# A change to a kernel

A Trainium2 kernel in raw Bass. Each change is traced through the code before it is run; then its result is given, and at the end why.

## The inputs

From the reference program:

~~~python
kernel_name = 'mk_recurrent_d1_jaxref_r8_2f2a8e'
~~~

The reference program's inputs, by name, type and shape:

~~~text
L0_attn_hidden_states: float32 [4, 256, 512]
L0_attn_W_in: float32 [2048, 512]
L0_attn_conv_w: float32 [1024, 4]
L0_attn_conv_b: float32 [1024]
L0_attn_Wx: float32 [64, 1024]
L0_attn_dt_ln_w: float32 [32]
L0_attn_b_ln_w: float32 [16]
L0_attn_c_ln_w: float32 [16]
L0_attn_Wdt: float32 [1024, 32]
L0_attn_dt_bias: float32 [1024]
L0_attn_A: float32 [1024, 16]
L0_attn_D_param: float32 [1024]
L0_attn_W_out: float32 [512, 1024]
L0_ffn_gate_w: float32 [8, 512]
L0_ffn_gate_b: float32 [8]
L0_ffn_expert_w: float32 [8, 512, 512]
L0_ffn_expert_b: float32 [8, 512]
~~~

## The kernel

This version passes the check below. Parts that the changes do not touch are left out, as marked.

~~~python
import concourse.bass as bass
from concourse import mybir
from contextlib import ExitStack
F32 = mybir.dt.float32
U32 = mybir.dt.uint32
ALU = mybir.AluOpType
ACT = mybir.ActivationFunctionType
AX = mybir.AxisListType
P = 128
BATCHES, STEPS, HID = 4, 256, 512
CHAN, STATES, TAPS, RANK = 1024, 16, 4, 32
SSM = RANK + 2 * STATES
EXPERTS = 8
TOKENS = BATCHES * STEPS
TT = TOKENS // P
TB = STEPS // P
KT = HID // P
JT = CHAN // P
UNITS = BATCHES * JT
NC = 4
CH = STATES // NC
CW = NC * STEPS
CHUNKS = UNITS * CH
GJ = 4
GW = TB * CHAN // GJ
ETILES = TT + EXPERTS - 1
SLOTS = ETILES * P
LN_EPS, RMS_EPS = 1e-5, 1e-6
PAIRS = UNITS // 2
BP = JT // 2
R_STATE, R_U, R_DELTA, R_YD = 6, 12, 4, 16
C_ID, C_TRI, C_ONE = 0, P, 2 * P
C_GRP = 3 * P
C_IOTA = C_GRP + SSM
C_IOTA8 = C_IOTA + EXPERTS
C_STEP = C_IOTA8 + EXPERTS
C_TILE = C_STEP + EXPERTS
C_MASK = C_TILE + ETILES
C_ALL = C_MASK + EXPERTS * TT
V_TAP, V_CB, V_DTB, V_D, V_A = 0, TAPS, TAPS + 1, TAPS + 2, TAPS + 3
V_ALL = V_A + STATES
SUM = 2
U_AT = ((), (2, 4, 9, 20), (0, 3, 6, 19), (3, 15, 17, 18))
G_AT = ((3, 4), (6, 8, 11, 19), (1, 4, 10, 18), (4, 6, 13, 17))
X_AT = (0, 23, 22, 22)
SILU_AT = (6, 23, 21, 21)
E_AT = (13, 15, 18, 21, 25, 27, 30, 31, 34, 39, 42, 45, 48, 52, 56)
O_AT = ((60, 65, 74, 75), (84, 87, 90, 101), (107, 113, 119, 121))
GATHER_AT, SILU_ROWS_AT = (58, 79, 100), (62, 85, 105)
LAST_O_AT = (116, 125)
AFTER = dict(TA=1, UA=2, UC=2, GA=1, XA=1, EV=1, BA=1, OM=2,
             XS=1, XM=1, XR=2, XP=2, XN=3)
BEFORE = dict(D=7, DX=6, DE=5, DP=5, DM=3)
XT_BEFORE, Y_AFTER, B_AFTER = 2, 1, 2
ROUTE_AT = (3, 3, 4, 4)
SCATTER_AT, SCATTER_EVERY = 5, 1
FIRST = ("XM", "XS", "UA", "FG", "OL", "E", "DP", "T", "XN", "G", "UC", "OM", "XR", "XP", "D", "XT", "X",
         "CH", "B", "LG", "U", "BL", "RT", "RO", "TA", "DE", "RP", "OF", "GA", "SC", "OA", "O", "DX", "SU",
         "OP", "LN", "XA", "Y", "BA", "BE", "DM", "EV", "OQ")
LAST = CHUNKS + SUM + Y_AFTER + 2
def timetable():
    at = {q: [] for q in range(-1, LAST + 1)}
    def put(q, *task):
        at[q].append(task)
    at[-1] = [("LN", 0), ("LN", 1), ("T", 0), ("T", 1), ("TA", 0), ("TA", 1), ("LN", 2), ("LN", 3), ("LN", 4),
              ("U", 0), ("UA", 0), ("UC", 0), ("U", 1), ("UA", 1), ("UC", 1), ("SU", 0), ("LN", 5),
              ("U", 2), ("UA", 2), ("UC", 2), ("SU", 1), ("U", 3), ("UA", 3), ("UC", 3), ("SU", 2), ("SU", 3),
              ("G", 0, 0), ("GA", 0, 0), ("LN", 6), ("LN", 7), ("X", 0), ("XS", 0), ("XM", 0), ("XR", 0),
              ("T", 2), ("XP", 0), ("TA", 2), ("XN", 0),
              ("D", 0), ("DX", 0), ("DE", 0), ("DP", 0), ("T", 3), ("LG", 0), ("LG", 1), ("DM", 0)]
    at[0] = [("TA", 3), ("G", 0, 1), ("T", 4), ("TA", 4), ("GA", 0, 1), ("T", 5), ("TA", 5),
             ("LG", 2), ("T", 6), ("TA", 6), ("T", 7), ("TA", 7), ("LG", 3), ("LG", 4)]
    at[1] = [("LG", 5)]
    at[2] = [("LG", 6), ("LG", 7)]
    for i in range(UNITS):
        put(CH * (i + 1) + SUM - 1 + Y_AFTER, "Y", i)
    for p in range(PAIRS):
        base = 2 * CH * p
        if p:
            for stage, steps in BEFORE.items():
                put(base - steps, stage, p)
        if p < PAIRS - 1:
            put(base + 2 * CH + SUM + B_AFTER, "B", p)
            put(base + 2 * CH + SUM + B_AFTER + AFTER["BA"], "BA", p)
    for b in range(BATCHES):
        base = max(b - 1, 0) * CH * JT
        for n, r in enumerate(U_AT[b]):
            p = BP * b + n
            put(base + r, "U", p)
            put(base + r + AFTER["UA"], "UA", p)
            put(base + r + AFTER["UC"], "UC", p)
        for n, r in enumerate(G_AT[b]):
            g = GJ - len(G_AT[b]) + n
            put(base + r, "G", b, g)
            put(base + r + AFTER["GA"], "GA", b, g)
        if b:
            for n in range(BP):
                put(base + SILU_AT[b], "SU", BP * b + n)
            put(base + X_AT[b], "X", b)
            for stage in ("XS", "XM", "XR", "XP", "XN"):
                put(base + X_AT[b] + AFTER[stage], stage, b)
        put(base + SILU_AT[b], "SG", b)
    for q, stage in zip(ROUTE_AT, ("CH", "RT", "RO", "RP")):
        put(q, stage)
    for n in range(TT):
# ... lines 106 to 133 left out
TIMES = timetable()
PLAN = [(q, TIMES[q]) for q in range(-1, LAST + 1)]
ORDER = [t for _, ts in PLAN for t in ts]
PE_KINDS = ("T", "U", "X", "XM", "D", "G", "RT", "XT", "E", "B", "O", "OP")
JOBS = [t for t in ORDER if t[0] in PE_KINDS]
BANK, BEFORE_IN_BANK, _had = {}, {}, [None, None]
for _t in JOBS:
    _b = 1 - BANK[("OP", 0)] if ("OP", 0) in BANK else len(BANK) % 2
    BANK[_t], BEFORE_IN_BANK[_t], _had[_b] = _b, _had[_b], _t
def ordinal(task):
    return [t for t in ORDER if t[0] == task[0]].index(task)
def ssm_moe_program(nc, x, w_u, w_g, chan, w_x, w_dt, norm_w, gate_b, gate_w, exp_w, exp_b, w_out, consts, out):
    xs = nc.dram_tensor("tokens_by_expert", (SLOTS, HID), F32, kind="Internal").ap()
    ys = nc.dram_tensor("expert_rows", (SLOTS, HID), F32, kind="Internal").ap()
    bc = nc.dram_tensor("bc_by_state", (BATCHES, 2 * STATES * STEPS), F32, kind="Internal").ap()
    ctx = ExitStack()
    with ctx:
        def sb(name, shape, dt=F32):
            return ctx.enter_context(nc.sbuf_tensor(name, shape, dt))
        def pb(name, shape):
            return ctx.enter_context(nc.psum_tensor(name, shape, F32))
        def sem(name):
            return ctx.enter_context(nc.semaphore(name))
        cst = sb("cst", [P, C_ALL])
        ident = cst[:, C_ID:C_ID + P]
        ch = sb("ch", [P, JT, V_ALL])
        rw = sb("rw", [P, EXPERTS])
        lnw = sb("lnw", [SSM, 1])
        wu = sb("wu", [P, JT, KT, P])
        wg = sb("wg", [P, KT, CHAN])
        wx = sb("wx", [P, JT, SSM])
        wdt = sb("wdt", [RANK, CHAN])
        gw = sb("gw", [P, KT, EXPERTS])
        shared = sb("shared", [P, TT * HID])
        xn = shared[:, :].rearrange("p (t h) -> p t h", t=TT)
        ew = shared[:, :].rearrange("p (s k h) -> p s k h", s=2, k=KT)
        wo = shared[:, :].rearrange("p (j h) -> p j h", j=JT)
        xnt = sb("xnt", [P, KT, TOKENS])
        ur = sb("ur", [P, R_U, STEPS])
        dl = sb("dl", [P, R_DELTA, STEPS])
        spx = sb("spx", [P, 2 * STEPS])
        ud = sb("ud", [P, 2, STEPS])
        st = sb("st", [P, R_STATE, CW])
        bb = sb("bb", [P, STATES * STEPS])
        cb = sb("cb", [P, STATES * STEPS])
        gt = sb("gt", [P, 2, TB, CHAN])
        ygt = sb("ygt", [P, 2, TB, P])
        yd = sb("yd", [P, R_YD, STEPS])
        xg = sb("xg", [P, 2, HID])
        xgt = sb("xgt", [P, KT, P])
        ebr = sb("ebr", [P, 2, HID])
        yr = sb("yr", [P, 2, HID])
        fg = sb("fg", [P, TB, HID])
        xr = sb("xr", [P, TB, HID])
        stats = sb("stats", [P, TT, 6])
        mv = sb("mv", [P, TT, 2])
        rstd = sb("rstd", [P, TT])
        half = sb("half", [P, 4])
        sq = sb("sq", [SSM, STEPS])[:, :]
        nt = sb("nt", [SSM, STEPS])
        NE = EXPERTS * TT
        at, scratch = 0, {}
        for name, size in (("eq", NE), ("cnt", 2 * NE), ("tot", NE), ("inc", NE), ("lg", NE), ("oneh", NE),
                           ("s8", 8 * EXPERTS), ("big", ETILES * EXPERTS)):
            scratch[name] = fg[:, :, :].rearrange("p t h -> p (t h)")[:, at:at + size]
            at += size
        eq, cnt, tot, inc, lg, oneh, big = (scratch[n] for n in ("eq", "cnt", "tot", "inc", "lg", "oneh", "big"))
        s8 = scratch["s8"].rearrange("p (a e) -> p a e", e=EXPERTS)
        slot = sb("slot", [P, TT], U32)
        ek = sb("ek", [P, ETILES], U32)
        dA = [pb(f"dA{s}", [P, CW]) for s in range(2)]
        wp = pb("wp", [P, 2 * STEPS])
# ... lines 206 to 215 left out
        l_xg = [sem(f"l_xg{s}") for s in range(2)]
        l_e = [sem(f"l_e{s}") for s in range(2)]
        l_xr = [sem(f"l_xr{t}") for t in range(TB)]
        l_fg = [sem(f"l_fg{t}") for t in range(TT)]
        s_zero, s_bc, s_scat = sem("s_zero"), sem("s_bc"), sem("s_scat")
        s_ys = [sem(f"s_ys{s}") for s in range(2)]
        s_out = [sem(f"s_out{t}") for t in range(TB)]
        exp_done, wb_done, scan_done, cm_done, nsum_done = (sem(n) for n in (
            "exp_done", "wb_done", "scan_done", "cm_done", "nsum_done"))
        filled = {n: sem(f"filled_{n}") for n in PE_KINDS + ("LG", "BL", "OQ", "OL")}
        freed = {n: sem(f"freed_{n}") for n in PE_KINDS[:-1] + ("LG", "BL")}
        cleared, zeroed, const_half = sem("cleared"), sem("zeroed"), sem("const_half")
# ... lines 228 to 238 left out
        def state(q):
            return st[:, q % R_STATE, :].rearrange("p (n t) -> p n t", n=NC)
        def bank(task):
            return mp[BANK[task]]
        def pair(ring, p, size):
            at = 2 * p % size
            return ring[:, at:at + 2, :].rearrange("p u t -> p (u t)")
        last_pair = wp[:, 0:STEPS], dA[0][:, 0:STEPS]
        def rows_of(b, tt):
            return fg[:, tt, :] if b < 2 else gt[:, 0, b - 2, tt * HID:(tt + 1) * HID]
        @block.sync
        def _(sp):
            def x_tile(t):
                return x[t * P:(t + 1) * P, :]
# ... lines 253 to 262 left out
            def store_bc(b):
                sp.wait_ge(freed["XM"], b + 1)
                sp.dma_start(bc[b].rearrange("(s t) -> s t", t=STEPS), nt[RANK:SSM, :]).then_inc(s_bc, 16)
            def load_bc(b, c, which):
                sp.wait_ge(s_bc, 16 * (b + 1))
                last = CH * JT * b - CH + c
                if which == 0:
                    if b:
                        sp.wait_ge(wb_done, last + 1)
                    src = bc[b, c * CW:(c + 1) * CW]
                    sp.dma_start(bb[:, c * CW:(c + 1) * CW], src.partition_broadcast(P)).then_inc(l_b[c], 16)
                else:
                    if b:
                        sp.wait_ge(cm_done, last + 1)
                    src = bc[b, (CH + c) * CW:(CH + c + 1) * CW]
                    sp.dma_start(cb[:, c * CW:(c + 1) * CW], src.partition_broadcast(P)).then_inc(l_c[c], 16)
            def load_expert_tokens(k):
                if k == 0:
                    sp.wait_ge(s_scat, 16 * TT)
                if k >= 2:
                    sp.wait_ge(filled["XT"], k - 1)
                sp.dma_start(xg[:, k % 2, :], xs[k * P:(k + 1) * P, :]).then_inc(l_xg[k % 2], 16)
            def load_expert_weights(k):
                s = k % 2
                if k == 0:
                    sp.wait_ge(s_scat, 16 * TT)
                    sp.wait_ge(freed["T"], TT)
                if k >= 2:
                    sp.wait_ge(filled["E"], k - 1)
                    sp.wait_ge(freed["E"], k - 1)
                e = sp.value_load(ek[0:1, k:k + 1], min_val=0, max_val=EXPERTS - 1)
                sp.dma_start(ew[:, s, :, :], exp_w[bass.ds(e, 1), :, :, :].rearrange("o p k h -> (o p) k h")).then_inc(l_e[s], 16)
                sp.dma_start(ebr[:, s, :], exp_b[bass.ds(e, 1), :].broadcast_to([P, HID])).then_inc(l_e[s], 16)
            def store_expert_tile(k):
                sp.wait_ge(freed["E"], k + 1)
                sp.dma_start(ys[k * P:(k + 1) * P, :], yr[:, k % 2, :]).then_inc(s_ys[k % 2], 16)
            def load_residual(b, tt):
                if b:
                    sp.wait_ge(s_out[tt], 16 * b)
                else:
                    sp.wait_ge(s_zero, 16)
                sp.dma_start(xr[:, tt, :], x_tile(TB * b + tt)).then_inc(l_xr[tt], 16)
            store_bc(0)
            for c in range(CH):
                load_bc(0, c, 0)
            for c in range(CH):
                load_bc(0, c, 1)
            for q, tasks in PLAN[1:]:
                b, r = divmod(q, CH * JT)
                if b + 1 < BATCHES and r >= 28:
                    load_bc(b + 1, r - 28, 0)
                if 1 <= b < BATCHES and r < CH:
                    load_bc(b, r, 1)
                for t in tasks:
# ... lines 317 to 321 left out
                    if t == ("SC", TT - 1):
                        sp.wait_ge(routed, 1)
                        for k in range(2):
                            load_expert_tokens(k)
                            load_expert_weights(k)
                    if t[0] == "XA" and t[1] + 2 < ETILES:
                        load_expert_tokens(t[1] + 2)
                    if t[0] == "EV":
                        store_expert_tile(t[1])
                        if t[1] + 2 < ETILES:
# ... lines 332 to 353 left out
        def _(pool):
            pool.memset(half[:, :], -0.5).then_inc(const_half, 1)
            pool.wait_ge(const_half, 1)
            for q, tasks in PLAN:
# ... lines 358 to 363 left out
                for t in tasks:
# ... lines 365 to 368 left out
                    if t == ("LN", 5):
                        pool.wait_ge(zeroed, 1)
                        pool.dma_start(xs.rearrange("(k p) h -> p k h", p=P),
                                       xr[:, 0:1, :].broadcast_to([P, ETILES, HID])).then_inc(s_zero, 16)
                    if t[0] == "DP":
                        p = t[1]
                        pool.wait_ge(spl_done, p + 1)
                        pool.wait_ge(freed["D"], p + 1)
                        d = pair(dl, p, R_DELTA)
                        nc.gpsimd.tensor_tensor(d, d, spx[:, :], ALU.add).then_inc(delta_done, 1)
                    if t[0] == "SC":
                        if t[1] == 0:
# ... lines 381 to 385 left out
                    if t[0] == "FG":
                        b = t[1]
                        if b == 0:
                            pool.wait_ge(s_ys[0], 16 * ((ETILES + 1) // 2))
                            pool.wait_ge(s_ys[1], 16 * (ETILES // 2))
                        if b == 1:
                            pool.wait_ge(out_done, TB * b)
# ... lines 393 to 399 left out
                    if t[0] == "OA":
                        _, b, tt = t
                        pool.wait_ge(freed["O"], 2 * (TB * b + tt + 1))
                        pool.wait_ge(l_xr[tt], 16 * (b + 1))
                        nc.gpsimd.tensor_tensor(xr[:, tt, :], xr[:, tt, :], rows_of(b, tt), ALU.add).then_inc(out_done, 1)
                    if t[0] == "OF":
                        pool.wait_ge(tail_mul, 1)
                        pool.wait_ge(l_xr[0], 16 * BATCHES)
                        nc.gpsimd.tensor_tensor(xr[:, 0, :], xr[:, 0, :], rows_of(BATCHES - 1, 0), ALU.add).then_inc(out_done, 1)
        @block.scalar
        def _(act):
            act.dma_start(cst[:, :], consts).then_inc(l_cst, 16)
            act.dma_start(ch[:, :, :], chan).then_inc(l_ch, 16)
            act.dma_start(wx[:, :, :], w_x).then_inc(l_wx, 16)
            act.dma_start(lnw[:, :], norm_w).then_inc(l_lnw, 16)
            act.dma_start(wdt[:, :], w_dt).then_inc(l_wdt, 16)
            act.dma_start(gw[:, :, :], gate_w).then_inc(l_gw, 16)
            act.dma_start(rw[:, :], gate_b.broadcast_to([P, EXPERTS])).then_inc(l_rw, 16)
            nc.scalar.preload_act_table_set("silu_and_others")
            act.wait_ge(l_ch, 16)
            def exps(q):
# ... lines 421 to 428 left out
                for n in range(NC):
                    at = V_A + NC * c + n
                    last = nc.scalar.activation(dA[q % 2][:, n * STEPS + 1:(n + 1) * STEPS], dl[:, i % R_DELTA, 1:STEPS],
                                                ACT.Exp, scale=ch[:, j, at:at + 1])
                last.then_inc(exp_done, 1)
            def skip(i):
                act.wait_ge(silu_u, i // 2 + 1)
                if i >= 2:
                    act.wait_ge(nsum_done, CH * (i - 2) + 1)
                j = i % JT
                nc.scalar.activation(ud[:, i % 2, :], ur[:, i % R_U, :], ACT.Copy,
                                     scale=ch[:, j, V_D:V_D + 1]).then_inc(ud_done, 1)
            def table(name):
                nc.scalar.preload_act_table_set(name)
            silus = ("SU", "SG", "SF")
            for q, tasks in PLAN:
                if 0 <= q < CHUNKS:
                    if q == 0:
                        exps(0)
                        skip(0)
                    if q + 1 < CHUNKS:
                        exps(q + 1)
                        if (q + 1) % CH == 0:
                            skip((q + 1) // CH)
                for at, t in enumerate(tasks):
                    n = ordinal(t)
                    if q >= 0 and t[0] in silus and (not at or tasks[at - 1][0] not in silus):
                        table("silu_and_others")
                    job = {"TA": "T", "UA": "U", "XS": "X", "GA": "G", "XA": "XT", "BA": "B", "DX": "D"}.get(t[0])
                    if job:
                        act.wait_ge(filled[job], n + 1)
                        m = bank((job,) + t[1:])
                    if t[0] == "TA":
                        nc.scalar.activation(xnt[:, :, t[1] * P:(t[1] + 1) * P],
                                             m[:, 0:KT * P].rearrange("p (k c) -> p k c", k=KT), ACT.Copy
                                             ).then_inc(freed["T"], 1)
                    if t[0] == "UA":
                        p = t[1]
                        if p >= R_U // 2:
                            before = p - R_U // 2
                            act.wait_ge(w_done, before + 1)
                            act.wait_ge(ud_done, 2 * before + 2)
                            act.wait_ge(filled["X"], before // BP + 1)
                        for h in range(2):
                            j = (2 * p + h) % JT
                            last = nc.scalar.activation(ur[:, (2 * p + h) % R_U, :], m[:, h * STEPS:(h + 1) * STEPS],
                                                        ACT.Identity, scale=ch[:, j, TAPS - 1:TAPS],
                                                        bias=ch[:, j, V_CB:V_CB + 1])
                        last.then_inc(ua_done, 1)
                    if t[0] == "XS":
                        b = t[1]
                        if b >= 1:
                            act.wait_ge(freed["XM"], b)
                            act.wait_ge(filled["D"], BP * b)
                            act.wait_ge(s_bc, 16 * b)
                        nc.scalar.activation(sq[:, :], m[0:SSM, 0:STEPS], ACT.Square).then_inc(sq_done, 1)
                        nc.scalar.activation(nt[:, :], m[0:SSM, 0:STEPS], ACT.Copy).then_inc(freed["X"], 1)
                    if t[0] == "XP":
                        act.wait_ge(ms_done, n + 1)
                        nc.scalar.activation(sq[:, :], sq[:, :], ACT.Ln).then_inc(rms_log, 1)
                        act.wait_ge(rms_log, n + 1)
                        nc.scalar.activation(sq[:, :], sq[:, :], ACT.Exp, scale=-0.5).then_inc(rms_done, 1)
                    if t[0] == "GA":
                        _, b, g = t
                        if b >= 2:
                            act.wait_ge(y_taken, JT * (b - 1))
                        tt, col = divmod(g * GW, CHAN)
                        nc.scalar.activation(gt[:, b % 2, tt, col:col + GW], m[:, 0:GW],
                                             ACT.Copy).then_inc(freed["G"], 1)
                    if t[0] == "XA":
                        if n:
                            act.wait_ge(filled["E"], n)
                        nc.scalar.activation(xgt[:, :, :], m[:, 0:KT * P].rearrange("p (k c) -> p k c", k=KT),
                                             ACT.Copy).then_inc(freed["XT"], 1)
                    if t[0] == "BA":
                        p = t[1]
                        if 2 * p >= R_YD:
                            act.wait_ge(filled["O"], 2 * TB * (p // BP - 1))
                        nc.scalar.activation(pair(yd, p, R_YD), m[:, 0:2 * STEPS], ACT.Copy).then_inc(freed["B"], 1)
                    if t[0] == "BE":
                        act.wait_ge(filled["BL"], t[1] + 1)
                        nc.scalar.activation(yd[:, (UNITS - 2 + t[1]) % R_YD, :], last_pair[t[1]], ACT.Copy
                                             ).then_inc(freed["BL"], 1)
                    if t[0] == "SU":
                        act.wait_ge(freed["U"], t[1] + 1)
                        u = pair(ur, t[1], R_U)
                        nc.scalar.activation(u, u, ACT.Silu).then_inc(silu_u, 1)
                    if t[0] == "SG":
                        b = t[1]
                        act.wait_ge(freed["G"], GJ * (b + 1))
                        g = gt[:, b % 2, :, :].rearrange("p t c -> p (t c)")
                        nc.scalar.activation(g, g, ACT.Silu).then_inc(silu_g, 1)
                    if t[0] == "SF":
                        b = t[1]
                        for tile in range(TB * b, TB * (b + 1) if b < 2 else TT):
                            act.wait_ge(l_fg[tile], 16)
# ... lines 525 to 527 left out
                    if q >= 0 and t[0] in silus and after not in silus or t == ("SU", BP - 1):
                        table("natural_log_exp_and_others")
                    if t[0] == "DX":
                        p = t[1]
                        if p >= R_DELTA // 2:
# ... lines 533 to 536 left out
                        for func in (ACT.Abs, ACT.Relu):
                            for h in range(2):
                                j = (2 * p + h) % JT
                                o = spx[:, h * STEPS:(h + 1) * STEPS] if func == ACT.Abs else dl[:, (2 * p + h) % R_DELTA, :]
                                last = nc.scalar.activation(o, m[:, h * STEPS:(h + 1) * STEPS], func,
                                                            bias=ch[:, j, V_DTB:V_DTB + 1])
                            if func == ACT.Abs:
                                last.then_inc(spx_done, 1)
                        last.then_inc(freed["D"], 1)
                    if t[0] == "DE":
                        p = t[1]
# ... lines 548 to 552 left out
        def _(dve):
            links = [0]
            def link(ins):
                links[0] += 1
                ins.then_inc(chain, 1)
                dve.wait_ge(chain, links[0])
            nc.vector.memset(xr[:, 0, :], 0.0).then_inc(zeroed, 1)
            for s in range(2):
                last = nc.vector.memset(dA[s][:, 0:CW].rearrange("p (n t) -> p n t", n=NC)[:, :, 0:1], 0.0)
            last.then_inc(cleared, 1)
            def product(q):
                i, c = divmod(q, CH)
                dve.wait_ge(l_b[c], 16 * (i // JT + 1))
                dve.wait_ge(w_done, i // 2 + 1)
                if q >= R_STATE:
                    dve.wait_ge(nsum_done, q - R_STATE + 1)
                nc.vector.tensor_tensor(state(q), wp[:, (i % 2) * STEPS:(i % 2 + 1) * STEPS].unsqueeze(1).broadcast_to([P, NC, STEPS]),
                                        bb[:, c * CW:(c + 1) * CW].rearrange("p (n t) -> p n t", n=NC),
                                        ALU.mult).then_inc(wb_done, 1)
            def scan(q):
                dve.wait_ge(exp_done, q + 1)
                dve.wait_ge(wb_done, q + 1)
                nc.vector.tensor_tensor_scan(st[:, q % R_STATE, :], dA[q % 2][:, :], st[:, q % R_STATE, :], 0.0,
                                             ALU.mult, ALU.add).then_inc(scan_done, 1)
            def layernorm(t):
                dve.wait_ge(l_x[t], 16)
                link(nc.vector.bn_stats(stats[:, t, :], xn[:, t, :]))
                link(nc.vector.bn_aggr(mv[:, t, :], stats[:, t, :]))
                nc.vector.tensor_scalar(mv[:, t, 1:2], mv[:, t, 1:2], LN_EPS, None, ALU.add).then_inc(var_done, 1)
                dve.wait_ge(rstd_done, t + 1)
                nc.vector.tensor_scalar(xn[:, t, :], xn[:, t, :], mv[:, t, 0:1], rstd[:, t:t + 1],
                                        ALU.subtract, ALU.mult).then_inc(xn_done, 1)
# ... lines 585 to 598 left out
            def choose(m):
                def v(a):
                    return a[:, :].rearrange("p (t e) -> p t e", e=EXPERTS)
                def by_expert(a):
                    return a.unsqueeze(1).broadcast_to([P, TT, EXPERTS])
                def by_tile(a):
                    return a.unsqueeze(2).broadcast_to([P, TT, EXPERTS])
                nc.vector.tensor_tensor(v(lg), m[:, 0:NE].rearrange("p (t e) -> p t e", e=EXPERTS),
                                        by_expert(rw[:, :]), ALU.add).then_inc(freed["LG"], 1)
                dve.wait_ge(freed["LG"], 1)
                link(nc.vector.tensor_reduce(s8[:, 0, :], v(lg), AX.X, ALU.max))
# ... lines 610 to 616 left out
            def route(m):
                nc.vector.tensor_copy(cnt[:, :], m[:, 0:2 * NE]).then_inc(freed["RT"], 1)
                dve.wait_ge(freed["RT"], 1)
                et = "p (e t) -> p e t"
                link(nc.vector.tensor_copy(tot[:, :].rearrange(et, e=EXPERTS),
                                           cnt[:, NE:2 * NE].rearrange("p (t e) -> p e t", e=EXPERTS)))
                link(nc.vector.tensor_tensor_scan(inc[:, :], cst[:, C_MASK:C_MASK + NE], tot[:, :], 0.0,
                                                  ALU.mult, ALU.add))
                link(nc.vector.tensor_tensor(tot[:, :], inc[:, :], tot[:, :], ALU.subtract))
                count = inc[:, :].rearrange(et, e=EXPERTS)[:, :, TT - 1:TT].broadcast_to([P, EXPERTS, TT])
                steps = cst[:, C_STEP:C_STEP + TT].unsqueeze(1).broadcast_to([P, EXPERTS, TT])
                link(nc.vector.tensor_tensor(eq[:, :].rearrange(et, e=EXPERTS), count, steps, ALU.is_gt))
                link(nc.vector.tensor_reduce(s8[:, 2, :], eq[:, :].rearrange(et, e=EXPERTS), AX.X, ALU.add))
                link(nc.vector.tensor_tensor_scan(s8[:, 3, :], cst[:, C_ONE:C_ONE + EXPERTS], s8[:, 2, :], 0.0,
                                                  ALU.mult, ALU.add))
                link(nc.vector.tensor_tensor(s8[:, 4, :], s8[:, 3, :], s8[:, 2, :], ALU.subtract))
                link(nc.vector.tensor_scalar(s8[:, 4, :], s8[:, 4, :], float(P), None, ALU.mult))
            def place():
                te = "p (t e) -> p t e"
                rank = eq[:, :].rearrange(te, e=EXPERTS)
                link(nc.vector.tensor_tensor(rank, cnt[:, 0:NE].rearrange(te, e=EXPERTS),
                                             tot[:, :].rearrange("p (e t) -> p t e", e=EXPERTS), ALU.add))
                link(nc.vector.tensor_tensor(rank, rank, s8[:, 4, :].unsqueeze(1).broadcast_to([P, TT, EXPERTS]), ALU.add))
                link(nc.vector.tensor_tensor(eq[:, :], eq[:, :], oneh[:, :], ALU.mult))
                link(nc.vector.tensor_reduce(s8[:, 5, :], rank, AX.X, ALU.add))
                link(nc.vector.tensor_copy(slot[:, :], s8[:, 5, :]))
                cmp = big[:, :].rearrange("p (k e) -> p k e", e=EXPERTS)
                link(nc.vector.tensor_tensor(cmp, s8[:, 3, :].unsqueeze(1).broadcast_to([P, ETILES, EXPERTS]),
                                             cst[:, C_TILE:C_TILE + ETILES].unsqueeze(2).broadcast_to([P, ETILES, EXPERTS]),
                                             ALU.is_le))
                link(nc.vector.tensor_reduce(lg[:, 0:ETILES], cmp, AX.X, ALU.add))
                nc.vector.tensor_scalar(ek[:, :], lg[:, 0:ETILES], float(EXPERTS - 1), None, ALU.min).then_inc(routed, 1)
            def delta_u(p):
                d = pair(dl, p, R_DELTA)
                dve.wait_ge(delta_done, p + 1)
                dve.wait_ge(silu_u, p + 1)
                if p:
                    dve.wait_ge(wb_done, 2 * CH * p)
                nc.vector.tensor_tensor(wp[:, :], d, pair(ur, p, R_U), ALU.mult).then_inc(w_done, 1)
            for q, tasks in PLAN:
                if 0 <= q < CHUNKS:
                    if q == 0:
                        product(0)
                    scan(q)
                    if q == 0:
                        product(1)
                    if q + 2 < CHUNKS:
                        product(q + 2)
                for t in tasks:
                    n = ordinal(t)
                    job = {"UC": "U", "XR": "XM", "RO": "RT", "EV": "E", "OM": "O"}.get(t[0])
                    if job:
                        dve.wait_ge(filled[job], n + 1)
                        m = bank((job,) + t[1:])
                    if t[0] == "LN":
                        layernorm(t[1])
                    if t[0] == "UC":
                        if n == 0:
                            dve.wait_ge(l_ch, 16)
                        conv(n, m)
                    if t[0] == "XR":
                        nc.vector.tensor_scalar(sq[:, :], m[0:SSM, 0:STEPS], RMS_EPS, None, ALU.add).then_inc(ms_done, 1)
                    if t[0] == "XN":
                        if n == 0:
                            dve.wait_ge(l_lnw, 16)
                            link(nc.vector.tensor_scalar(lnw[:, :], lnw[:, :], -0.5, None, ALU.mult))
                        dve.wait_ge(rms_done, n + 1)
                        dve.wait_ge(freed["X"], n + 1)
                        m = bank(("XM", t[1]))
                        r = m[0:SSM, STEPS:2 * STEPS]
                        link(nc.vector.scalar_tensor_tensor(out=r, in0=m[0:SSM, 0:STEPS], scalar=RMS_EPS, in1=sq,
                                                            op0=ALU.add, op1=ALU.mult))
                        link(nc.vector.tensor_tensor(r, r, sq, ALU.mult))
                        link(nc.vector.scalar_tensor_tensor(out=r, in0=r, scalar=-3.0, in1=sq, op0=ALU.add, op1=ALU.mult))
                        nc.vector.scalar_tensor_tensor(out=nt[:, :], in0=r, scalar=lnw[:, 0:1], in1=nt[:, :],
                                                       op0=ALU.mult, op1=ALU.mult).then_inc(freed["XM"], 1)
                    if t[0] == "CH":
                        dve.wait_ge(l_cst, 16)
                        dve.wait_ge(l_rw, 16)
                        dve.wait_ge(filled["LG"], TT)
                        choose(logits)
                    if t[0] == "RO":
                        route(m)
                    if t[0] == "RP":
                        place()
                    if t[0] == "DM":
                        delta_u(n)
                    if t[0] == "Y":
                        i = t[1]
                        b, j = divmod(i, JT)
                        dve.wait_ge(nsum_done, CH * (i + 1))
                        dve.wait_ge(silu_g, b + 1)
                        if i >= 2:
                            dve.wait_ge(filled["B"], i // 2)
                        nc.vector.tensor_tensor(ygt[:, i % 2, :, :], ysum, gt[:, b % 2, :, j * P:(j + 1) * P],
                                                ALU.mult).then_inc(y_taken, 1)
                    if t[0] == "EV":
                        if n >= 2:
                            dve.wait_ge(s_ys[n % 2], 16 * (n // 2))
                        nc.vector.tensor_tensor(yr[:, n % 2, :], m[:, 0:HID], ebr[:, n % 2, :],
                                                ALU.add).then_inc(freed["E"], 1)
                    if t[0] == "OM":
                        _, b, tt, h = t
                        cols = slice(h * STEPS, (h + 1) * STEPS)
                        dve.wait_ge(silu_f, min(b, 2) + 1)
                        f = rows_of(b, tt)[:, cols]
                        nc.vector.tensor_tensor(f, m[:, 0:STEPS], f, ALU.mult).then_inc(freed["O"], 1)
                    if t[0] == "OF":
                        dve.wait_ge(filled["OL"], 1)
                        dve.wait_ge(silu_f, 3)
                        for tt in range(TB):
                            f = rows_of(BATCHES - 1, tt)
                            nc.vector.tensor_tensor(f, bank(("OP", tt))[:, 0:HID], f, ALU.mult).then_inc(tail_mul, 1)
                        dve.wait_ge(tail_mul, TB)
                        dve.wait_ge(l_xr[1], 16 * BATCHES)
                        nc.vector.tensor_tensor(xr[:, 1, :], xr[:, 1, :], f, ALU.add).then_inc(tail_done, 1)
        @block.tensor
        def _(pe):
            def mm(o, l, r, start, stop):
                return nc.tensor.matmul(o, l, r, start=start, stop=stop, skip_group_check=True)
            def flip(o, src, start=True, stop=True):
                return nc.tensor.matmul(o, src, ident, is_transpose=True, start=start, stop=stop, skip_group_check=True)
            def sum_states(q):
                i, c = divmod(q, CH)
                if c == 0:
# ... lines 742 to 746 left out
                    for tt in range(TB):
                        flip(ysum[:, tt, :], ud[:, i % 2, tt * P:(tt + 1) * P], start=(tt == 0), stop=False)
                pe.wait_ge(cm_done, q + 1)
                for n in range(NC):
                    for tt in range(TB):
                        at = n * STEPS + tt * P
                        last = flip(ysum[:, tt, :], st[:, q % R_STATE, at:at + P], start=False,
                                    stop=(c == CH - 1 and n == NC - 1))
                last.then_inc(nsum_done, 1)
            pe.wait_ge(l_cst, 16)
            for q, tasks in PLAN:
# ... lines 758 to 760 left out
                for t in tasks:
# ... lines 762 to 784 left out
                    if t[0] == "X":
# ... lines 786 to 788 left out
                        for j in range(JT):
                            if j % 2 == 0:
                                pe.wait_ge(silu_u, BP * b + j // 2 + 1)
                            last = mm(m[0:SSM, 0:STEPS], wx[:, j, :], ur[:, (JT * b + j) % R_U, :], j == 0, j == JT - 1)
                    if t[0] == "XM":
                        pe.wait_ge(sq_done, n + 1)
                        last = mm(m[0:SSM, 0:STEPS], cst[0:SSM, C_GRP:C_GRP + SSM], sq[:, :], True, True)
                    if t[0] == "D":
                        p = t[1]
                        b = p // BP
                        if n == 0:
                            pe.wait_ge(l_wdt, 16)
                        pe.wait_ge(freed["XM"], b + 1)
                        for h in range(2):
                            j = (2 * p + h) % JT
                            last = mm(m[:, h * STEPS:(h + 1) * STEPS], wdt[:, j * P:(j + 1) * P], nt[0:RANK, :], True, True)
                    if t[0] == "G":
                        _, b, g = t
# ... lines 807 to 810 left out
                        pe.wait_ge(freed["T"], TB * (b + 1))
                        for k in range(KT):
                            last = mm(m[:, 0:GW], xnt[:, k, at:at + P], wg[:, k, col:col + GW], k == 0, k == KT - 1)
                    if t[0] == "LG":
                        tt = t[1]
                        if n == 0:
                            pe.wait_ge(l_gw, 16)
                        pe.wait_ge(freed["T"], tt + 1)
                        for k in range(KT):
                            last = mm(logits[:, tt * EXPERTS:(tt + 1) * EXPERTS], xnt[:, k, tt * P:(tt + 1) * P], gw[:, k, :],
                                      k == 0, k == KT - 1)
                    if t[0] == "RT":
                        pe.wait_ge(oneh_done, 1)
                        mm(m[:, 0:NE], cst[:, C_TRI:C_TRI + P], oneh[:, :], True, True)
                        last = mm(m[:, NE:2 * NE], cst[:, C_ONE:C_ONE + P], oneh[:, :], True, True)
                    if t[0] == "XT":
                        pe.wait_ge(l_xg[n % 2], 16 * (n // 2 + 1))
                        for k in range(KT):
                            last = flip(m[:, k * P:(k + 1) * P], xg[:, n % 2, k * P:(k + 1) * P])
                    if t[0] == "E":
                        pe.wait_ge(freed["XT"], n + 1)
                        pe.wait_ge(l_e[n % 2], 32 * (n // 2 + 1))
                        for k in range(KT):
                            last = mm(m[:, 0:HID], xgt[:, k, :], ew[:, n % 2, k, :], k == 0, k == KT - 1)
                    if t[0] == "B":
                        p = t[1]
                        pe.wait_ge(y_taken, 2 * p + 2)
                        for h in range(2):
                            for tt in range(TB):
                                at = h * STEPS + tt * P
                                last = flip(m[:, at:at + P], ygt[:, h, tt, :])
                    if t[0] == "O":
                        _, b, tt, h = t
                        if n == 0:
                            pe.wait_ge(l_wo, 16)
                        pe.wait_ge(freed["B"], BP * (b + 1))
                        for j in range(JT):
                            last = mm(m[:, 0:STEPS], yd[:, (JT * b + j) % R_YD, tt * P:(tt + 1) * P],
                                      wo[:, j, h * STEPS:(h + 1) * STEPS], j == 0, j == JT - 1)
                    if t[0] == "BL":
                        h = t[1]
                        pe.wait_ge(y_taken, UNITS - 1 + h)
                        if h == 0:
                            pe.wait_ge(wb_done, CHUNKS)
                        else:
                            pe.wait_ge(scan_done, CHUNKS - 1)
                        for tt in range(TB):
                            last = flip(last_pair[h][:, tt * P:(tt + 1) * P], ygt[:, h, tt, :])
                    if t[0] in ("OP", "OQ", "OL"):
                        if t[0] == "OP":
                            pe.wait_ge(freed["B"], PAIRS - 2 + t[1])
                            parts = ((t[1], range(0, JT - 4 + 2 * t[1])),)
                        elif t[0] == "OQ":
                            pe.wait_ge(freed["BL"], 1)
                            parts = (0, range(JT - 4, JT - 1)), (1, range(JT - 2, JT - 1))
# ... lines 866 to 868 left out
                        for tt, tiles in parts:
                            for j in tiles:
                                last = mm(bank(("OP", tt))[:, 0:HID],
                                          yd[:, (JT * (BATCHES - 1) + j) % R_YD, tt * P:(tt + 1) * P],
                                          wo[:, j, :], j == 0, j == JT - 1)
                    last.then_inc(filled[t[0]], 1)
                if sum_last and 0 <= q - SUM < CHUNKS:
                    sum_states(q - SUM)
# ... lines 877 to 890 left out
def kernel(**inputs):
# ... lines 892 to 895 left out
    def tiled(a, tiles):
        return a.reshape(tiles, P, -1).transpose(1, 0, 2)
# ... lines 898 to 917 left out
    args = [nc.dram_tensor(k, v.shape, mybir.dt.from_np(v.dtype), kind="ExternalInput").ap() for k, v in arrays.items()]
    out = nc.dram_tensor("out", (TOKENS, HID), F32, kind="ExternalOutput").ap()
# ... lines 920 to 923 left out
~~~

## The check

Each version is built for the chip and then run in the instruction-level simulator with its race detector on. The run must end, and the outputs must be finite and agree with the reference within bounds. A version can fail by a data race, a semaphore race, a deadlock, NaN or inf, wrong values, a read of memory that it has not written, or a refusal by the build. The simulator fills memory that was never written with NaN and refuses most reads of bytes that still belong to an earlier tile. The race detector takes semaphore waits and drains, with what follows from them, as order. Queue order serves between TensorE's matmuls and transposes, except in the row-tile case below; on another engine it does not order a compute instruction's write after an earlier compute instruction's read, whatever the distance. It also counts as data races, when nothing orders them, two engines on one PSUM bank and 32-partition quadrant, reads included; two matmuls from different row tiles of one tiling mode into one bank and quadrant; and two Pool instructions in which different Q7 cores both read or both write the same 16 partitions, the cores being counted from each operand's start partition. A wait on an engine's compute instruction covers its earlier compute instructions. Most reads of SBUF or PSUM bytes last written under another tensor's name are refused, padding included.

## Change 1, to the kernel above

~~~diff
--- before.py
+++ after.py
@@ -56,7 +56,7 @@
 SCATTER_AT, SCATTER_EVERY = 5, 1
 FIRST = ("XM", "XS", "UA", "FG", "OL", "E", "DP", "T", "XN", "G", "UC", "OM", "XR", "XP", "D", "XT", "X",
          "CH", "B", "LG", "U", "BL", "RT", "RO", "TA", "DE", "RP", "OF", "GA", "SC", "OA", "O", "DX", "SU",
-         "OP", "LN", "XA", "Y", "BA", "BE", "DM", "EV", "OQ")
+         "OP", "LN", "EV", "XA", "Y", "BA", "BE", "DM", "OQ")
 LAST = CHUNKS + SUM + Y_AFTER + 2
 def timetable():
     at = {q: [] for q in range(-1, LAST + 1)}
@@ -181,7 +181,7 @@
         yd = sb("yd", [P, R_YD, STEPS])
         xg = sb("xg", [P, 2, HID])
         xgt = sb("xgt", [P, KT, P])
-        ebr = sb("ebr", [P, 2, HID])
+        ebr = sb("ebr", [1, 2, HID])
         yr = sb("yr", [P, 2, HID])
         fg = sb("fg", [P, TB, HID])
         xr = sb("xr", [P, TB, HID])
@@ -292,7 +292,7 @@
                     sp.wait_ge(freed["E"], k - 1)
                 e = sp.value_load(ek[0:1, k:k + 1], min_val=0, max_val=EXPERTS - 1)
                 sp.dma_start(ew[:, s, :, :], exp_w[bass.ds(e, 1), :, :, :].rearrange("o p k h -> (o p) k h")).then_inc(l_e[s], 16)
-                sp.dma_start(ebr[:, s, :], exp_b[bass.ds(e, 1), :].broadcast_to([P, HID])).then_inc(l_e[s], 16)
+                sp.dma_start(ebr[:, s, :], exp_b[bass.ds(e, 1), :]).then_inc(l_e[s], 16)
             def store_expert_tile(k):
                 sp.wait_ge(freed["E"], k + 1)
                 sp.dma_start(ys[k * P:(k + 1) * P, :], yr[:, k % 2, :]).then_inc(s_ys[k % 2], 16)
@@ -454,7 +454,7 @@
                     n = ordinal(t)
                     if q >= 0 and t[0] in silus and (not at or tasks[at - 1][0] not in silus):
                         table("silu_and_others")
-                    job = {"TA": "T", "UA": "U", "XS": "X", "GA": "G", "XA": "XT", "BA": "B", "DX": "D"}.get(t[0])
+                    job = {"TA": "T", "UA": "U", "XS": "X", "GA": "G", "XA": "XT", "EV": "E", "BA": "B", "DX": "D"}.get(t[0])
                     if job:
                         act.wait_ge(filled[job], n + 1)
                         m = bank((job,) + t[1:])
@@ -500,6 +500,10 @@
                             act.wait_ge(filled["E"], n)
                         nc.scalar.activation(xgt[:, :, :], m[:, 0:KT * P].rearrange("p (k c) -> p k c", k=KT),
                                              ACT.Copy).then_inc(freed["XT"], 1)
+                    if t[0] == "EV":
+                        if n >= 2:
+                            act.wait_ge(s_ys[n % 2], 16 * (n // 2))
+                        nc.scalar.activation(yr[:, n % 2, :], m[:, 0:HID], ACT.Copy).then_inc(freed["E"], 1)
                     if t[0] == "BA":
                         p = t[1]
                         if 2 * p >= R_YD:
@@ -664,7 +668,7 @@
                         product(q + 2)
                 for t in tasks:
                     n = ordinal(t)
-                    job = {"UC": "U", "XR": "XM", "RO": "RT", "EV": "E", "OM": "O"}.get(t[0])
+                    job = {"UC": "U", "XR": "XM", "RO": "RT", "OM": "O"}.get(t[0])
                     if job:
                         dve.wait_ge(filled[job], n + 1)
                         m = bank((job,) + t[1:])
@@ -710,11 +714,6 @@
                             dve.wait_ge(filled["B"], i // 2)
                         nc.vector.tensor_tensor(ygt[:, i % 2, :, :], ysum, gt[:, b % 2, :, j * P:(j + 1) * P],
                                                 ALU.mult).then_inc(y_taken, 1)
-                    if t[0] == "EV":
-                        if n >= 2:
-                            dve.wait_ge(s_ys[n % 2], 16 * (n // 2))
-                        nc.vector.tensor_tensor(yr[:, n % 2, :], m[:, 0:HID], ebr[:, n % 2, :],
-                                                ALU.add).then_inc(freed["E"], 1)
                     if t[0] == "OM":
                         _, b, tt, h = t
                         cols = slice(h * STEPS, (h + 1) * STEPS)
@@ -830,8 +829,9 @@
                     if t[0] == "E":
                         pe.wait_ge(freed["XT"], n + 1)
                         pe.wait_ge(l_e[n % 2], 32 * (n // 2 + 1))
+                        mm(m[:, 0:HID], cst[0:1, C_ONE:C_ONE + P], ebr[:, n % 2, :], True, False)
                         for k in range(KT):
-                            last = mm(m[:, 0:HID], xgt[:, k, :], ew[:, n % 2, k, :], k == 0, k == KT - 1)
+                            last = mm(m[:, 0:HID], xgt[:, k, :], ew[:, n % 2, k, :], False, k == KT - 1)
                     if t[0] == "B":
                         p = t[1]
                         pe.wait_ge(y_taken, 2 * p + 2)
~~~

### Trace

1. Hunks in order.
   - `FIRST`: `"EV"` moves from after `"DM"` to before `"XA"`.
   - `ebr` shrinks from `[P, 2, HID]` to `[1, 2, HID]`.
   - The bias DMA loses its broadcast; it still adds 16 to `l_e[s]`.
   - ACT's job map gains `"EV": "E"`, with a wait on `filled["E"]`.
   - ACT gains the EV block: wait `s_ys`, read the mp bank, write `yr`, increment `freed["E"]`.
   - DVE's job map loses EV.
   - DVE's EV block goes, with its waits on `filled["E"]` and `s_ys`.
   - PE's E job gains a leading matmul from `cst` and `ebr`; the four others now have start False.

2. Does the reorder change the banks? `JOBS` filters `ORDER` by `PE_KINDS`, and EV is not among them. The relative order of PE jobs, and so `BANK` and `BEFORE_IN_BANK`, stay as they were. The sort itself is in left-out lines of timetable, as are the placements of XT, XA, E and EV. The constants indicate XT at e-2, XA at e-1, E at e and EV at e+1.

3. Shapes of the bias path. `exp_b[bass.ds(e, 1), :]` is [1, 512], and `ebr[:, s, :]` is [1, 512]. Both DMAs of a tile still complete before `l_e[n % 2] >= 32 * (n // 2 + 1)`: 32 for n=0 and 1, 128 for n=7, 256 for n=14. PE is now the reader of `ebr`, and it sits behind that wait. The refill for k waits `filled["E"] >= k - 1`, whose increment rides on the last matmul of E(k-2), after the bias matmul. Write and read are ordered both ways.

4. Is the new matmul legal and correct? lhsT `cst[0:1, C_ONE:C_ONE + P]` is [1,128] and rhs is [1,512], both fp32 in SBUF from partition 0. The output is 512 fp32, exactly one 2 KiB bank. Is that `cst` block all ones? The constants are left out, but PE's RT job uses the whole block as lhsT for column totals of `oneh` on every partition, and `route` its first `EXPERTS` columns as scan multiplier, which only ones satisfy. PE waits `l_cst` before its loop.

5. Accumulation flags. The bias matmul has start True over 128 partitions and 512 columns, so it clears the bits of the bank and overwrites. The four matmuls with start False then add over the same elements, as the Trainium skill's "PSUM — Partial Sum Buffer" describes. The result is bias + xgt·ew, the old sum in another order.

6. Does a one-row matmul beside 128-row ones count as different row tiles? The check names two row tiles of one tiling mode. A K=1 operand at partition 0 takes the first row group; the next matmuls use the full array, another mode, with row start 0 also. The Trainium skill's "TensorE: Matmul & The Clock Gate" says MATMULs start and complete in program order. No second row tile of the small mode writes this bank in the group.

7. The ACT read. `activation(yr[:, n % 2, :], m[:, 0:HID], ACT.Copy)` reads PSUM and writes SBUF, legal for ScalarE. `m` comes from `bank(("E",) + t[1:])` after `filled["E"] >= n + 1`. Copy is filler in every table set by the Trainium skill's "ScalarE: Activation LUTs", so its place between table switches does not matter.

8. `yr` reuse. n=2 waits `s_ys[0] >= 16`, n=7 waits `s_ys[1] >= 48`, n=14 waits `s_ys[0] >= 112`, the count of stores 0, 2, ..., 12. SP's store k waits `freed["E"] >= k + 1`, raised only by ACT now. Stores k and k+2 on one semaphore are kept apart by EV(k+2). No ambiguous count results.

9. What did DVE's removed waits cover? Scratch in `fg` is overwritten by FG loads on Pool, after `s_ys`. The chain is now: `place` ends in `routed`, SP waits `routed` before the weight loads, PE waits `l_e`, ACT waits `filled["E"]`, SP stores, Pool waits `s_ys`. DVE's scratch use still precedes. `xr` residual loads do not touch `yr`. The next job in the E bank waits through the `freed` mechanism, whose count is unchanged; the waiting lines are left out.

10. Can ACT now block itself? A cycle between ACT and PE needs, directly or through another engine, E(k), or a job before it on PE, to wait for an ACT task behind EV(k); or the job sharing E(k)'s bank two places later, or one behind it on PE, to be awaited by an ACT task ahead of EV(k). Of ACT's tasks, ahead of EV in one step stand XS, UA, XP, TA, DE, GA, DX, SU, SG, SF.
    - q=13: E0, XT1. EV0 and XA1 fall in step 14. XT1's bank predecessor is B at 12. EV0 first is sound.
    - q=19: G, XT3; XT3 follows E2 in its bank, EV2 is at 19, and GA of that G is at 20.
    - q=23: XT4, X. X follows E3 (EV3 at 22), XS at 24. Closed.
    - q=25: E4, D4, XT5. XT5 shares E4's bank and needs EV4 at 26. Ahead of EV4 stands DX of D4, and D4 precedes XT5 on PE. D4 needs `freed["XM"]`, from XN on DVE at 26, fed by XP at 25. XA5 comes after EV4, which is what the `FIRST` move secures; the old order would have put XA5 ahead while XT5 waited for EV4.

11. Later steps. q=28: XT6, B; B follows E5, EV5 at 28, BA at 29. q=29 to 31: XT7, E6, E7; XA7 at 30 waits `filled["E"] >= 7`, E6, whose bank predecessor B was freed at 29; EV6 at 31. q=32: XT8 after E6, U after E7 (EV7 at 32), UA at 34. q=34: E8 follows G (GA at 34), EV8 at 35. q=40: XT10 follows U of 38, UA at 40 standing before EV9. q=42: E10, G; G follows D (DX at 42), XT11 at 43 follows E10, and GA at 43 is already satisfied. q=50: G follows E12, EV12 at 49. q=52: E13, B; B waits UC at 53, with UA ahead of EV13. q=54: XT14 follows E13, EV13 at 53. q=56: E14 follows X. No cycle closes.

12. SP's order. With EV before XA, where EV(k) and XA(k+1) fall in one step, SP stores k and loads weights k+2 before tokens k+3. E(k) needs tokens and weights loaded at earlier steps: for k=5, tokens at XA3 (20), weights at EV3 (22). The store of k-2 for EV(k) lies at least one E interval back. SP's `load_bc` at q=28 waits `wb_done >= 29`, product(28) issued at DVE step 26. Nothing there needs EV ahead of itself.

13. Weighing. No printed line yields a fault. The riskiest new access is ACT's in-line wait for E(k), with bank sharing around q=25; it is closed by EV standing ahead of XA and D4 ahead of XT5. The riskiest new read, PE on `ebr`, is closed by `l_e` and `filled["E"]`. The remaining risk is the left-out part of timetable and the bank waits. A pass is forecast.

Verdict before the run: it passes the check (chance of passing: 88 in 100).

### Result

The version passed the check. It also gave the right result on a Trainium2 chip.

## Why change 1 passed

A near version deadlocked:

~~~text
DeadlockException: Deadlock detected!
simulate(): machine quiescent with 5 timeline(s) still parked — deadlock:
  Core 0: ACT waits for PE, PE waits for ACT.
  Core 0: ACT is stuck at I-1464 (EventSemaphore, just before kernel.py:501): filled_XT (Sem166) is 5 and must be >= 6. PE I-4521 (Matmult, kernel.py:737) would add 1, but comes 4 instructions after I-4517, where PE is stuck; 9 more instructions would add to it.
  Core 0: PE is stuck at I-4517 (EventSemaphore, just before kernel.py:737): freed_E (Sem183) is 4 and must be >= 5. ACT I-1468 (Activation, kernel.py:506) would add 1, but comes 3 instructions after I-1464, where ACT is stuck; 10 more instructions would add to it.
[cut]
~~~

From that version to this one:

~~~diff
--- before.py
+++ after.py
@@ -57,5 +57,5 @@
 FIRST = ("XM", "XS", "UA", "FG", "OL", "E", "DP", "T", "XN", "G", "UC", "OM", "XR", "XP", "D", "XT", "X",
          "CH", "B", "LG", "U", "BL", "RT", "RO", "TA", "DE", "RP", "OF", "GA", "SC", "OA", "O", "DX", "SU",
-         "OP", "LN", "XA", "Y", "BA", "BE", "DM", "EV", "OQ")
+         "OP", "LN", "EV", "XA", "Y", "BA", "BE", "DM", "OQ")
 LAST = CHUNKS + SUM + Y_AFTER + 2
 def timetable():
~~~

The risk is that ACT now runs EV in line with XA, while XT can need the bank that EV frees. At step 26 ACT has both `("EV", 4)` and `("XA", 5)`. By the printed constants E4 and XT5 fall in step 25, and D4 (8·4−7 = 25) lies between them on PE. Alternating banks put XT5 on E4's bank, so PE needs `freed["E"] >= 5` before XT5. `FIRST`, with `"EV", "XA"`, makes ACT issue EV4 first. EV4 waits only for `filled["E"]` and `s_ys`; E4 is ahead of XT5 on PE, so neither wait depends on XA5.

The near version has XA first. Its message shows this pair: ACT I-1464 waits for filled_XT to go from 5 to 6, PE I-4517 waits for freed_E to go from 4 to 5, and the EV that would raise it, ACT I-1468, stands behind I-1464. In the kernel before the change EV ran on DVE, so ACT's XA wait could not hold it back.

The deciding rule comes from the code and the message: an engine blocked on a wait never reaches the increment behind it. The bias also holds: one `start` True matmul covers the whole bank and the four others add to it, as the PSUM page of the Trainium skill states.

The trace in hindsight. Step 10 decided it: it found XT5 on E4's bank, EV4 and XA5 both at step 26, and said the old order would put XA5 ahead. The message confirms exactly that pair, with counts 5 of 6 and 4 of 5. Steps 2, 10, 11 and 12 rested on left-out timetable, bank-wait and weight-load lines, read from constants; step 4 rested on unseen constants, inferred from the RT job and `route`. The result settles the doubts over the timetable and those waits, and over the ones block for correct values. The chip run also gave the right result with the one-row matmul of step 6.

To carry over. When a PSUM evacuation moves to an engine that also evacuates later jobs of the same alternating banks, list each step holding both and check that the one freeing the bank is issued before the wait for the job that needs it.
